# A change to a kernel

A Trainium2 kernel in raw Bass. Each change is traced through the code before it is run; then its result is given, and at the end why.

## The inputs

The reference program's inputs, by name, type and shape:

~~~text
x: float32 [16, 112, 256]
ctx_1024: float32 [16, 375, 256]
L0_attn_Wq: float32 [256, 256]
L0_attn_bq: float32 [256]
L0_attn_Wk: float32 [256, 256]
L0_attn_bk: float32 [256]
L0_attn_Wv: float32 [256, 256]
L0_attn_bv: float32 [256]
L0_attn_Wo: float32 [256, 256]
L0_attn_bo: float32 [256]
L0_attn_relpos_table: float32 [128, 256]
L0_attn_ln_gamma: float32 [256]
L0_attn_ln_beta: float32 [256]
L0_attn_Wrk: float32 [256, 256]
L0_attn_brk: float32 [256]
L0_attn_Wrq: float32 [256, 256]
L0_attn_brq: float32 [256]
L0_xattn_Wq: float32 [256, 256]
L0_xattn_Wk: float32 [256, 256]
L0_xattn_Wv: float32 [256, 256]
L0_xattn_gru_wih: float32 [768, 256]
L0_xattn_gru_whh: float32 [768, 256]
L0_xattn_gru_bih: float32 [768]
L0_xattn_gru_bhh: float32 [768]
L0_xattn_slot_norm_w: float32 [256]
L0_xattn_input_norm_w: float32 [256]
L0_ffn_w_gate: float32 [704, 256]
L0_ffn_w_up: float32 [704, 256]
L0_ffn_w_down: float32 [256, 704]
~~~

## The kernel

This version passes the check below. Parts that the changes do not touch are left out, as marked.

~~~python
from contextlib import ExitStack
import concourse.bass as bass
from concourse import mybir
F32 = mybir.dt.float32
I32 = mybir.dt.int32
ALU = mybir.AluOpType
ACT = mybir.ActivationFunctionType
AX = mybir.AxisListType
P = 128
B, S, D = 16, 112, 256
NH, HD, WIN = 16, 16, 128
M_CTX = 375
I_FF = 704
T = B * S
KT = D // P
HH = NH // 2
BH = B * HH
LN_EPS = 1e-5
NEG = -1.0e30
def decoder_kernel(nc, a, out, debug=None):
    with ExitStack() as ctx:
        ident = ctx.enter_context(nc.sbuf_tensor("ident", [P, P], F32))
        x_tok = ctx.enter_context(nc.sbuf_tensor("x_tok", [S, B, D], F32))
        project_and_attend(nc, a, ident, x_tok)
        if debug == "attn":
            return dump(nc, out, x_tok)
        x_T = ctx.enter_context(nc.sbuf_tensor("x_T1", [P, KT, T], F32))
        w_gu = ctx.enter_context(nc.sbuf_tensor("w_gu", [WR, 2 * WT, D], F32))
        w_dn = ctx.enter_context(nc.sbuf_tensor("w_dn", [P, KT, I_FF], F32))
        with ExitStack() as inner:
            w = SlotWeights(nc, inner)
            join_and_fold(nc, a, ident, x_tok, x_T, w)
            if debug == "join":
                return dump(nc, out, x_tok)
            rounds(nc, a, ident, x_T, w, w_gu, w_dn)
        feed_forward(nc, ident, x_tok, x_T, w_gu, w_dn, out)
def after(eng, sem, count):
    if not (isinstance(count, int) and count <= 0):
        eng.wait_ge(sem, count)
def wait_apart(eng, settled, sem, count):
    if isinstance(count, int):
        after(eng, sem, count)
    else:
        count = eng.to_reg(count)
        eng.wait_ge(*settled)
        eng.wait_ge(sem, count)
def steps(eng, n, body, head=1, tail=0):
    for i in range(head):
        body(i)
    with eng.Fori(head, n - tail) as i:
# ... lines 51 to 53 left out
def by_pairs(eng, step):
    for b in range(4):
        step(b, b % 2)
    with eng.Fori(2, B // 2 - 2) as n:
        step(2 * n, 0)
        step(2 * n + 1, 1)
    for b in range(B - 4, B):
        step(b, b % 2)
def exists(b):
    return not isinstance(b, int) or 0 <= b < B
BLK = 16
QK = 8
EXPONENT = 0x7F800000
SHRINK = 1.0 - 2.0 ** -23
MAGIC = 1.5 * 2.0 ** 22
WR = 88
WT = I_FF // WR
class Quant:
    def __init__(self, sb, name, parts, n):
        self.n, self.parts, self.nb = n, parts, n // BLK
        self.amax = sb(name + "_amax", [parts, self.nb])
        self.scale = sb(name + "_scale", [parts, self.nb])
        self.inv = sb(name + "_inv", [parts, self.nb])
        self.y = sb(name + "_y", [parts, n])
        self.m = sb(name + "_m", [parts, n])
def blocks(t):
# ... lines 80 to 105 stand in the diff
def dump(nc, out, t):
    with nc.semaphore("dump_sem") as s, nc.Block() as block:
        @block.sync
        def _(sp):
            sp.dma_start(out.rearrange("b s d -> s b d"), t[:, :, :]).then_inc(s, 16)
            sp.wait_ge(s, 16)
def project_and_attend(nc, a, ident, o_tok):
    with ExitStack() as ctx:
        def sb(name, shape, dt=F32):
            return ctx.enter_context(nc.sbuf_tensor(name, shape, dt))
        def sem(name):
            return ctx.enter_context(nc.semaphore(name))
        q_scr = nc.dram_tensor("q_scratch", [4, P, T], F32, kind="Internal").ap()
        qk_T = sb("qk_T", [P, 4, T])
        v_tok = sb("v_tok", [S, B, NH, HD + 1])
        rel_T = sb("rel_T", [P, 4, 240])
        head_mask = sb("head_mask", [P, HH])
        project(nc, a, ident, qk_T, v_tok, rel_T, head_mask, q_scr)
        attend(nc, ident, qk_T, v_tok, rel_T, head_mask, q_scr, o_tok)
def project(nc, a, ident, qk_T, v_tok, rel_T, head_mask, q_scr):
    PAIR = 2 * S
    NP = B // 2
    with ExitStack() as ctx:
        def sb(name, shape, dt=F32):
            return ctx.enter_context(nc.sbuf_tensor(name, shape, dt))
        def ps(name, shape):
            return ctx.enter_context(nc.psum_tensor(name, shape, F32))
        def sem(name):
            return ctx.enter_context(nc.semaphore(name))
# ... lines 135 to 149 left out
        tr_ps = ps("tr_ps", [P, 2, 512])
        qk_ps = ps("qk_ps", [P, 4, 512])
        v_ps = ps("v_ps", [P, 2, 512])
# ... lines 153 to 191 left out
        def _(pool):
# ... lines 193 to 198 left out
            pool.affine_select(out=ident[:, :], in_=ident[:, :], compare_op=ALU.not_equal, fill=1.0,
                               base=0, pattern=[[-1, P]], channel_multiplier=1).then_inc(s_id, 1)
            pool.wait_ge(s_mask, 1)
            pool.affine_select(out=head_mask[:, :], in_=head_mask[:, :], compare_op=ALU.is_ge, fill=0.0,
                               base=0, pattern=[[-HD, HH]], channel_multiplier=1).then_inc(s_mask, 1)
            pool.wait_ge(s_mask, 2)
            pool.affine_select(out=head_mask[:, :], in_=head_mask[:, :], compare_op=ALU.is_ge, fill=0.0,
                               base=HD - 1, pattern=[[HD, HH]], channel_multiplier=-1).then_inc(s_mask, 1)
# ... lines 207 to 210 left out
        def _(act):
# ... lines 212 to 233 left out
            def pairs(n):
                for u in range(2):
                    i = 2 * n + u
                    act.wait_ge(s_tr, i + 1)
                    after(act, s_mm, i - 1)
# ... lines 239 to 241 left out
        def _(pe):
# ... lines 243 to 260 left out
            def turn(i, u, count):
                pe.wait_ge(s_x[u], 16 * count)
                after(pe, s_te, i - 1)
# ... lines 264 to 268 left out
            def multiply(i, u):
                pe.wait_ge(s_te, i + 1)
                after(pe, s_qke, i)
# ... lines 272 to 275 left out
                after(pe, s_ve, i)
# ... lines 277 to 292 left out
        def _(dve):
# ... lines 294 to 300 left out
            dve.tensor_scalar(rel_rs[:, :], rel_mv[:, :, 1], LN_EPS, None, ALU.add).then_inc(s_rel, 1)
            dve.wait_ge(s_relp, 1)
            for t in range(2):
                dve.tensor_scalar(rel_tab[:, t], rel_tab[:, t], rel_mv[:, t, 0:1], rel_rs[:, t:t + 1],
                                  ALU.subtract, ALU.mult).then_inc(s_rel, 1)
            dve.wait_ge(s_rel, 7)
            dve.tensor_tensor(rel_tab[:, :, :], rel_tab[:, :, :], ln_gb[:, 0:1].broadcast_to([P, 2, D]), ALU.mult).then_inc(s_rel, 1)
            dve.wait_ge(s_rel, 8)
            dve.tensor_tensor(rel_e[:, :, :], rel_tab[:, :, :], ln_gb[:, 1:2].broadcast_to([P, 2, D]), ALU.add).then_inc(s_rel, 1)
            dve.wait_ge(s_w, 6 * 16)
            dve.wait_ge(s_const, 3)
            def pairs(i):
                dve.wait_ge(s_mm, i + 1)
                dve.tensor_tensor(qk_T[:, :, bass.ds(i * PAIR, PAIR)], qk_ps[:, :, 0:PAIR],
                                  qk_bias[:, :].unsqueeze(2).broadcast_to([P, 4, PAIR]), ALU.add).then_inc(s_qke, 1)
                dve.tensor_tensor(v_tok[:, bass.ds(2 * i, 2), :, 0:HD],
                                  v_ps[0:S, :, 0:D].rearrange("s b (h d) -> s b h d", h=NH),
                                  v_bias[:, :].rearrange("s (o h d) -> s o h d", o=1, h=NH).broadcast_to([S, 2, NH, HD]),
                                  ALU.add).then_inc(s_ve, 1)
            steps(dve, NP, pairs)
def attend(nc, ident, qk_T, v_tok, rel_T, head_mask, q_scr, o_tok):
    NB = 4
    NC = S // NB
    scale = 1.0 / float(3 * HD) ** 0.5
    with ExitStack() as ctx:
        def sb(name, shape, dt=F32):
            return ctx.enter_context(nc.sbuf_tensor(name, shape, dt))
        def ps(name, shape):
            return ctx.enter_context(nc.psum_tensor(name, shape, F32))
        def sem(name):
            return ctx.enter_context(nc.semaphore(name))
# ... lines 332 to 341 left out
        inv = sb("inv", [S, 2, HH])
        big = ps("big", [P, 4, 512])
        pt_ps = ps("pt_ps", [P, 2, 512])
        o_ps = ps("o_ps", [P, 2, 512])
# ... lines 346 to 363 left out
        NT = B
        @block.vector
        def _(dve):
            def spreads(half, base, which):
                src = qk_T[:, 2 * which:2 * which + 2].rearrange("p f (b t) -> p f b t", b=B)[:, half]
                for c in range(NC):
                    g = base + c
                    after(dve, s_rm, g - 3)
                    dve.tensor_tensor(spread[:, c % 4].rearrange("p n (b h) -> p n b h", b=B),
                                      src[:, :, c * NB:(c + 1) * NB].rearrange("p b n -> p n b").unsqueeze(3).broadcast_to([P, NB, B, HH]),
                                      head_mask[:, :].unsqueeze(1).unsqueeze(1).broadcast_to([P, NB, B, HH]),
                                      ALU.mult).then_inc(s_sp, 1)
            def add(t, b, u):
                dve.wait_ge(s_log, t + 1)
                after(dve, s_pt, t - 1)
                dve.tensor_tensor(soft[:, u].rearrange("s (k h) j -> s k h j", k=2),
                                  big[0:S, 2 * u:2 * u + 2, 0:4 * S].rearrange("s k (h j) -> s k h j", h=4),
                                  p2c[:, :, bass.ds(b * HH, HH)].rearrange("s j (k h) -> s k h j", k=2),
                                  ALU.add).then_inc(s_add, 1)
            def row_max(t, u):
                dve.wait_ge(s_add, t + 1)
                dve.tensor_reduce(top[:, u], soft[:, u], AX.X, ALU.max).then_inc(s_max, 1)
            def neg_max(t, u):
                dve.wait_ge(s_max, t + 1)
                after(dve, s_exp, t - 1)
                dve.tensor_scalar(neg_top[:, u], top[:, u], -scale, None, ALU.mult).then_inc(s_neg, 1)
            def norm(t, b, half, u):
                dve.wait_ge(s_pv, t + 1)
                after(dve, s_o, t - 1)
                dve.reciprocal(inv[:, u], o_ps[0:S, u, 0:HH * (HD + 1)].rearrange("s (h d) -> s h d", h=HH)[:, :, HD]).then_inc(s_inv, 1)
                dve.wait_ge(s_inv, t + 1)
                dve.tensor_tensor(o_tok[:, b, bass.ds(half * P, P)].rearrange("s (h d) -> s h d", h=HH),
                                  o_ps[0:S, u, 0:HH * (HD + 1)].rearrange("s (h d) -> s h d", h=HH)[:, :, 0:HD],
                                  inv[:, u].unsqueeze(2).broadcast_to([S, HH, HD]), ALU.mult).then_inc(s_o, 1)
            def half_(half):
# ... lines 399 to 402 left out
                def logits(t, b, u):
                    add(t, b, u)
# ... lines 405 to 423 left out
        def _(act):
            def relative(base, dst, half):
                for c in range(NC):
                    g = base + c
                    act.wait_ge(s_rm, g + 1)
                    act.copy(dst[:, c * NB:(c + 1) * NB].rearrange("s n m -> s (n m)"), big[0:S, c % 4, :]).then_inc(s_re, 1)
            def expo(t, u):
                act.wait_ge(s_neg, t + 1)
                for h in range(HH):
                    ins = act.activation(soft[:, u, h], soft[:, u, h], ACT.Exp, scale=scale, bias=neg_top[:, u, h:h + 1])
                ins.then_inc(s_exp, 1)
            def evac(t, u):
                act.wait_ge(s_pt, t + 1)
                after(act, s_pv, t - 1)
# ... lines 438 to 455 left out
        def _(pool):
# ... lines 457 to 462 left out
            for half in range(2):
                for c in range(NC):
                    pool.wait_ge(s_re, half * 2 * NC + c + 1)
                    pool.affine_select(out=p2c[:, c * NB:(c + 1) * NB], in_=p2c[:, c * NB:(c + 1) * NB],
                                       compare_op=ALU.is_ge, fill=NEG, base=-NB * c,
# ... lines 468 to 475 left out
        def _(sp):
            def rows(t, b, half, u):
                after(sp, s_log, t - 1)
                for dst, f in ((lhs, half), (rhs, 2 + half)):
                    src = q_scr[f].rearrange("(h d) (b t) -> d h b t", d=HD, b=B)[:, :, b]
                    sp.dma_start(dst[S:P, u], src).then_inc(s_rows[u], 16)
# ... lines 482 to 487 left out
        def _(pe):
            def relative(base, which, half):
                for c in range(NC):
                    g = base + c
                    pe.wait_ge(s_sp, g + 1)
                    after(pe, s_re, g - 3)
# ... lines 494 to 499 left out
            def logits(t, u, count):
                pe.wait_ge(s_stage, t + 1)
                pe.wait_ge(s_rows[u], 32 * count)
                after(pe, s_add, t - 1)
# ... lines 504 to 507 left out
            def turn(t, u):
                pe.wait_ge(s_exp, t + 1)
                after(pe, s_pte, t)
# ... lines 511 to 513 left out
            def values(t, b, half, u):
                pe.wait_ge(s_pte, t + 1)
                after(pe, s_o, t - 1)
# ... lines 517 to 546 left out
class SlotWeights:
    def __init__(self, nc, ctx):
        def sb(name, shape):
            return ctx.enter_context(nc.sbuf_tensor(name, shape, F32))
# ... lines 551 to 557 left out
def join_and_fold(nc, a, ident, x_tok, x_T, w):
    NG = 6
    with ExitStack() as ctx:
        def sb(name, shape, dt=F32):
            return ctx.enter_context(nc.sbuf_tensor(name, shape, dt))
        def ps(name, shape):
            return ctx.enter_context(nc.psum_tensor(name, shape, F32))
        def sem(name):
            return ctx.enter_context(nc.semaphore(name))
# ... lines 567 to 588 left out
        f_ps = ps("f_ps", [P, 3, 512])
        ot_ps = ps("ot_ps", [P, 512])
        y_ps = ps("y_ps", [P, 2, 512])
        yt_ps = ps("yt_ps", [P, 512])
# ... lines 593 to 615 left out
        def _(sp):
# ... lines 617 to 622 left out
            with sp.Fori(0, B // 2 - 1) as n:
# ... lines 624 to 627 left out
        def _(pool):
# ... lines 629 to 631 left out
            def stage(b, u):
                wait_apart(pool, (s_c, 2), s_ot, b - 1)
                pool.tensor_copy(o_st[:, u], x_tok[:, b]).then_inc(s_st, 1)
            def finish(b, u):
# ... lines 636 to 638 left out
                pool.tensor_copy(x_tok[:, b], y_n[:, u]).then_inc(s_cp, 1)
# ... lines 640 to 647 left out
            with pool.Fori(1, B // 2 - 1) as n:
                two(n)
            two(B // 2 - 1, last=True)
        @block.scalar
        def _(act):
# ... lines 653 to 666 left out
            for k in range(KT):
                act.wait_ge(s_f, 5 + k)
                act.activation(w.gx[:, k].rearrange("p (n m) -> p n m", n=2), f_ps[:, 0:2, 0:3 * P], ACT.Copy,
                               scale=in_w[:, k:k + 1]).then_inc(s_fe, 1)
            def one(b, u):
                act.wait_ge(s_ot, b + 1)
                after(act, s_y, b - 1)
# ... lines 674 to 685 left out
            with act.Fori(1, B // 2 - 1) as n:
                two(n)
            two(B // 2 - 1, last=True)
        @block.vector
        def _(dve):
            dve.wait_ge(s_fw, 10 * 16)
            dve.tensor_tensor(w.b_rz[:, :], bih[:, 0:4], bhh[:, 0:4], ALU.add).then_inc(s_fb, 1)
            dve.tensor_scalar(w.b_hn[:, :], bhh[:, 4:6], 0.5, None, ALU.mult).then_inc(s_fb, 1)
            dve.tensor_copy(w.b_in[:, :], bih[:, 4:6]).then_inc(s_fb, 1)
            dve.wait_ge(s_fb, 1)
            dve.tensor_scalar(w.b_rz[:, :], w.b_rz[:, :], 0.5, None, ALU.mult).then_inc(s_fb, 1)
            for k in range(KT):
                dve.wait_ge(s_f, 7 + k)
                dve.scalar_tensor_tensor(out=w.scores[:, k], in0=f_ps[:, 2, 0:D], scalar=slot_w[:, k:k + 1],
                                         in1=in_row[:, :], op0=ALU.mult, op1=ALU.mult).then_inc(s_fe, 1)
            dve.wait_ge(s_w, 32)
            def xb(b, u, count):
                dve.wait_ge(s_x[u], 16 * count)
                dve.tensor_tensor(x_in[:, u], x_in[:, u], bo[:, :], ALU.add).then_inc(s_xb, 1)
            def norm(b, u):
                dve.wait_ge(s_xb, b + 1)
                dve.wait_ge(s_y, b + 1)
                dve.tensor_tensor(y[:, u], y_ps[0:S, u, 0:D], x_in[:, u], ALU.add).then_inc(s_ya, 1)
# ... lines 709 to 713 left out
                dve.tensor_scalar(rs[:, u], mv[:, u, 1:2], LN_EPS, None, ALU.add).then_inc(s_var, 1)
                dve.wait_ge(s_rs, b + 1)
                after(dve, s_yt, b - 1)
                after(dve, s_cp, b - 1)
                dve.tensor_scalar(y_n[:, u], y[:, u], mv[:, u, 0:1], rs[:, u], ALU.subtract, ALU.mult).then_inc(s_yn, 1)
# ... lines 719 to 723 left out
            steps(dve, B // 2, two)
        @block.tensor
        def _(pe):
            pe.wait_ge(s_fw, 10 * 16)
            for k in range(KT):
                for i, src in enumerate((wih, whh)):
                    after(pe, s_fe, 2 * k + i)
                    for j in range(NG):
                        mm = pe.transpose(f_ps[:, j // 3, (j % 3) * P:(j % 3 + 1) * P], src[:, j, k * P:(k + 1) * P], ident[:, :])
# ... lines 733 to 748 left out
            def turn_o(b, u):
                pe.wait_ge(s_st, b + 1)
                after(pe, s_ote, b)
# ... lines 752 to 754 left out
            def project_o(b, u):
                pe.wait_ge(s_ote, b + 1)
                after(pe, s_ya, b - 1)
# ... lines 758 to 760 left out
            def turn_y(b, u):
                pe.wait_ge(s_yn, b + 1)
                after(pe, s_yte, b)
# ... lines 764 to 777 left out
            with pe.Fori(1, B // 2 - 1) as n:
                two(n)
            two(B // 2 - 1, last=True)
def rounds(nc, a, ident, x_T, w, w_gu, w_dn):
    GB = 4
    G = B // GB
    GT = GB * S
    MT, MP = 3, M_CTX // 3
    CH = GB
    R = 3
    RMS_EPS = 1e-6
    with ExitStack() as ctx:
        def sb(name, shape, dt=F32):
            return ctx.enter_context(nc.sbuf_tensor(name, shape, dt))
        def ps(name, shape):
            return ctx.enter_context(nc.psum_tensor(name, shape, F32))
        def sem(name):
            return ctx.enter_context(nc.semaphore(name))
# ... lines 796 to 822 left out
        gate = ps("gate_ps", [P, 4, 512])
        sc = ps("score_ps", [P, 2, 512])
        u_ps = ps("update_ps", [P, 2, 512])
# ... lines 826 to 828 left out
        s_qw = sem("weight_quant_chain")
# ... lines 830 to 866 left out
        def all_rounds(eng, one):
            with eng.Fori(0, G // 2) as gg:
# ... lines 869 to 888 left out
        def _(pool):
# ... lines 890 to 892 left out
            def chunk(n, v, k, u):
                wait_apart(pool, (s_k, 2), s_csq, n + 1)
                pool.tensor_scalar(rstd[:, u], ssq[:, u], 1.0 / D, RMS_EPS, ALU.mult, ALU.add).then_inc(s_cvar, 1)
# ... lines 896 to 899 left out
                pool.tensor_tensor(t, t, rstd[:, u].unsqueeze(2).broadcast_to([MP, CH, D]), ALU.mult).then_inc(s_cn, 1)
# ... lines 901 to 904 left out
        def _(act):
            def chunk(n, v, k, u, count):
                act.wait_ge(s_ctx[v], 16 * count)
                after(act, s_crs, n - 1)
                wait_apart(act, (s_k, 2), s_csq, n)
                for i in range(CH):
                    ins = act.activation(junk[:, i], cn[:, v, k * CH + i], ACT.Square, accum_out=ssq[:, u, i:i + 1])
                ins.then_inc(s_csq, 1)
# ... lines 913 to 922 left out
            def one(rd, g, v, r):
# ... lines 924 to 930 left out
                for k in range(KT):
                    act.wait_ge(s_hn, 2 * rd + k + 1)
                    act.activation(hn[:, k], gate[:, 3 if k == 0 else 0, 0:GT], ACT.Identity, scale=0.5,
                                   bias=w.b_hn[:, k:k + 1]).then_inc(s_hne, 1)
                for b in range(GB):
                    act.wait_ge(s_nm, GB * rd + b + 1)
                    for j in range(MT):
                        ins = act.activation(ex[:, b % 2, j], ss[:, b % 2, j], ACT.Exp,
                                             bias=nmx[:, b % 2, j:j + 1], accum_out=sm[:, b % 2, j:j + 1])
                    ins.then_inc(s_ex, 1)
                for k in range(KT):
                    act.wait_ge(s_r, 2 * rd + k + 1)
                    act.activation(tr[:, k], gate[:, 1 + k, 0:GT], ACT.Tanh, scale=0.5, bias=w.b_rz[:, k:k + 1]).then_inc(s_re, 1)
                chunk(rd + 3, 1 - v, r, (3 * v + r + 1) % 2, loads(v))
                for k in range(KT):
                    act.wait_ge(s_xne, 2 * rd + k + 1)
                    act.activation(tn[:, k], tn[:, k], ACT.Tanh, bias=w.b_in[:, k:k + 1]).then_inc(s_n, 1)
                for k in range(KT):
                    act.wait_ge(s_z, 2 * rd + k + 1)
                    act.activation(tz[:, k], sc[:, k, 0:GT], ACT.Tanh, scale=0.5,
                                   bias=w.b_rz[:, 2 + k:3 + k]).then_inc(s_ze, 1)
                turned(rd + 3, 1 - v, r)
            with act.Fori(0, G // 2) as gg:
                def loads(v):
                    return gg + 1 + v
                for c in range(2 * R):
                    one(6 * gg + c, 2 * gg + c // R, c // R, c % R)
        @block.vector
        def _(dve):
            def weight_piece(rd, gg, c):
                if c < 4:
                    q, piece = q_gu, w_gu[:, bass.ds(WT * gg + 2 * c, 2)].rearrange("r t d -> r (t d)")
                else:
                    q, piece = q_dn, w_dn[:, gg, (c - 4) * (I_FF // 2):(c - 3) * (I_FF // 2)]
                dve.wait_ge(s_w, 3 * 16)
                for i in range(QK):
                    quantise(dve, q, piece, s_qw, (QK + 1) * rd, i)
                dve.wait_ge(s_qw, (QK + 1) * rd + QK)
                dve.tensor_tensor(blocks(piece), blocks(q.y[:, :]), over(q.scale, q.parts, q.nb), ALU.mult).then_inc(s_qw, 1)
            def one(rd, g, v, r, gg):
                h = h_of(g)
                dve.wait_ge(s_rt, rd + 1)
                dve.reciprocal(rsb[:, :], rt[:, :]).then_inc(s_rs, 1)
                def softmax(b):
                    n = GB * rd + b
                    u = b % 2
                    dve.wait_ge(s_sc, n + 1)
                    dve.tensor_tensor(ss[:, u], sc[0:MP, u, 0:MT * S].rearrange("m (j s) -> m j s", j=MT),
                                      rsb[0:MP, b * S:(b + 1) * S].unsqueeze(1).broadcast_to([MP, MT, S]), ALU.mult).then_inc(s_ssc, 1)
                    dve.wait_ge(s_ssc, n + 1)
                    dve.tensor_reduce(mx[:, u], ss[:, u], AX.X, ALU.max).then_inc(s_mx, 1)
                    dve.wait_ge(s_mx, n + 1)
                    dve.tensor_scalar(nmx[:, u], mx[:, u], -1.0, None, ALU.mult).then_inc(s_nm, 1)
                def attn(b):
                    n = GB * rd + b
                    u = b % 2
                    dve.wait_ge(s_ex, n + 1)
                    dve.reciprocal(rsm[:, u], sm[:, u]).then_inc(s_rsm, 1)
                    dve.wait_ge(s_rsm, n + 1)
                    dve.tensor_tensor(at[:, u], ex[:, u], rsm[:, u].unsqueeze(2).broadcast_to([MP, MT, S]), ALU.mult).then_inc(s_at, 1)
                def update(b):
                    n = GB * rd + b
                    u = b % 2
                    dve.wait_ge(s_up, n + 1)
                    dve.tensor_scalar(cs[:, u], u_ps[:, u, KT * S:(KT + 1) * S], RMS_EPS, None, ALU.add).then_inc(s_c1, 1)
                    dve.wait_ge(s_c1, n + 1)
                    dve.reciprocal(cs[:, u], cs[:, u]).then_inc(s_c2, 1)
                    dve.wait_ge(s_c2, n + 1)
                    dve.tensor_tensor(up[:, :, b], u_ps[:, u, 0:KT * S].rearrange("p (k s) -> p k s", k=KT),
                                      cs[:, u].unsqueeze(1).broadcast_to([P, KT, S]), ALU.mult).then_inc(s_upe, 1)
# ... lines 1001 to 1014 left out
                for k in range(KT):
                    dve.wait_ge(s_re, 2 * rd + k + 1)
                    dve.wait_ge(s_hne, 2 * rd + k + 1)
                    dve.scalar_tensor_tensor(out=tr[:, k], in0=tr[:, k], scalar=1.0, in1=hn[:, k], op0=ALU.add, op1=ALU.mult).then_inc(s_rh, 1)
                for k in range(KT):
                    dve.wait_ge(s_rh, 2 * rd + k + 1)
                    dve.wait_ge(s_xn, 2 * rd + k + 1)
                    dve.tensor_tensor(tn[:, k], gate[:, 3 if k == 0 else 0, 0:GT], tr[:, k], ALU.add).then_inc(s_xne, 1)
                for k in range(KT):
                    dve.wait_ge(s_n, 2 * rd + k + 1)
                    dve.tensor_tensor(dh[:, k], h[:, k], tn[:, k], ALU.subtract).then_inc(s_d, 1)
                for k in range(KT):
                    dve.wait_ge(s_d, 2 * rd + k + 1)
                    dve.wait_ge(s_ze, 2 * rd + k + 1)
                    dve.scalar_tensor_tensor(out=dh[:, k], in0=tz[:, k], scalar=1.0, in1=dh[:, k], op0=ALU.add, op1=ALU.mult).then_inc(s_zd, 1)
                    dve.wait_ge(s_zd, 2 * rd + k + 1)
                    dve.scalar_tensor_tensor(out=h[:, k], in0=dh[:, k], scalar=0.5, in1=tn[:, k], op0=ALU.mult, op1=ALU.add).then_inc(s_h, 1)
# ... lines 1032 to 1035 left out
        def _(pe):
# ... lines 1037 to 1044 left out
            for k in range(R):
                after(pe, s_cte, 2 * k)
# ... lines 1047 to 1089 left out
                pe.wait_ge(s_cte, 2 * (rd + 3))
                scores(0)
                pe.wait_ge(s_rt, rd + 1)
                scores(1)
                gates(gate[:, 1], w.gh, 0, h, True, False)
                update(0)
                scores(2)
                update(1)
                scores(3)
                gates(gate[:, 2], w.gh, 1, h, True, False)
                update(2)
                update(3)
                pe.wait_ge(s_ssc, GB * (rd + 1))
                for k in range(KT):
                    gates(sc[:, k], w.gh, 2 + k, h, True, False)
                pe.wait_ge(s_upe, GB * (rd + 1))
                gates(gate[:, 1], w.gx, 0, u, False, True).then_inc(s_r, 1)
                gates(gate[:, 2], w.gx, 1, u, False, True).then_inc(s_r, 1)
                pe.wait_ge(s_hne, 2 * (rd + 1))
                gates(gate[:, 3], w.gx, 4, u, True, True).then_inc(s_xn, 1)
                gates(gate[:, 0], w.gx, 5, u, True, True).then_inc(s_xn, 1)
                for k in range(KT):
                    gates(sc[:, k], w.gx, 2 + k, u, False, True).then_inc(s_z, 1)
                turn(rd + 3, 1 - v, r)
            all_rounds(pe, one)
def feed_forward(nc, ident, x_tok, x_T, w_gu, w_dn, out):
# ... lines 1116 to 1121 stand in the diff
            return ctx.enter_context(nc.sbuf_tensor(name, shape, dt))
        def ps(name, shape):
            return ctx.enter_context(nc.psum_tensor(name, shape, F32))
        def sem(name):
            return ctx.enter_context(nc.semaphore(name))
        wgu_T = sb("wgu_T", [P, KT, N2])
        wdn_T = sb("wdn_T", [P, IT, D])
        nhalf = sb("ffn_neg_half", [S, 1])
        qx = [Quant(sb, f"q_x{i}", S, D) for i in range(2)]
        qh = [Quant(sb, f"q_h{i}", S, I_FF) for i in range(2)]
        st = sb("slots_T_staged", [P, 2, KT, S])
        y2 = sb("y2", [S, 2, D])
        stat2 = sb("stat2", [S, 2, 6])
        mv2 = sb("mv2", [S, 2, 2])
        rs2 = sb("rs2", [S, 2, 1])
        xq = sb("xq", [S, 2, D])
        xq_T = sb("xq_T", [P, 2, KT, S])
        sg = sb("silu_gate", [S, 2, I_FF])
        hh = sb("hidden", [S, 2, I_FF])
        hq = sb("hq", [S, 2, I_FF])
        hq_T = sb("hq_T", [P, 2, IT, S])
        y3 = sb("y3", [S, 2, D])
        stat3 = sb("stat3", [S, 2, 6])
        mv3 = sb("mv3", [S, 2, 2])
# ... lines 1146 to 1155 stand in the diff
        s_st = sem("slots_staged")
        s_ts = sem("slots_transposed")
        s_y2 = sem("y2_chain")
        s_v2 = sem("var2_ready")
        s_p2 = sem("rstd2_ready")
        s_x2 = sem("x2_ready")
        s_qx = sem("x_quant_chain")
        s_xq = sem("xq_ready")
        s_tx = sem("xq_transposed")
        s_xe = sem("xq_T_ready")
        s_gu = sem("gate_up_multiplied")
        s_sg = sem("silu_ready")
        s_hh = sem("hidden_ready")
        s_qh = sem("hidden_quant_chain")
        s_hq = sem("hq_ready")
        s_th = sem("hq_transposed")
        s_he = sem("hq_T_ready")
        s_dn = sem("down_multiplied")
        s_y3 = sem("y3_chain")
        s_v3 = sem("var3_ready")
        s_p3 = sem("rstd3_ready")
        s_o = sem("out_ready")
        s_out = [sem(f"out_stored_{i}") for i in range(2)]
        block = ctx.enter_context(nc.Block())
        @block.sync
        def _(sp):
            def two(n):
                for u in range(2):
                    b = 2 * n + u
                    sp.wait_ge(s_o, b + 1)
                    sp.dma_start(out[b], o_st[:, u]).then_inc(s_out[u], 16)
            with sp.Fori(0, B // 2) as n:
                two(n)
            for u in range(2):
                sp.wait_ge(s_out[u], 16 * (B // 2))
        @block.gpsimd
        def _(pool):
            pool.memset(nhalf[:, :], -0.5).then_inc(s_c, 1)
            pool.wait_ge(s_c, 1)
            def pow2(b, u):
                pool.wait_ge(s_v2, b + 1)
                pool.tensor_tensor(rs2[:, u], rs2[:, u], nhalf[:, :], ALU.pow).then_inc(s_p2, 1)
            def pow3(b, u):
# ... lines 1199 to 1208 stand in the diff
            for b in range(2):
                pow2(b, b)
                scale_x(b, b)
# ... lines 1212 to 1224 stand in the diff
            def stage(b, u):
                wait_apart(act, (s_c, 1), s_ts, b - 1)
                act.copy(st[:, u], x_T[:, :, bass.ds(b * S, S)]).then_inc(s_st, 1)
            def xq_out(b, u):
                act.wait_ge(s_tx, b + 1)
                after(act, s_gu, b - 1)
                act.copy(xq_T[:, u].rearrange("p k s -> p (k s)"), xq_ps[:, 0:KT * S]).then_inc(s_xe, 1)
            def silu(b, u):
                act.wait_ge(s_gu, b + 1)
                after(act, s_hh, b - 1)
                act.activation(sg[:, u, 0:512], gu_ps[0:S, 0, :], ACT.Silu)
                act.activation(sg[:, u, 512:I_FF], gu_ps[0:S, 1, 0:I_FF - 512], ACT.Silu).then_inc(s_sg, 1)
            def hq_out(b, u):
                act.wait_ge(s_th, b + 1)
                after(act, s_dn, b - 1)
                act.copy(hq_T[:, u, 0:4].rearrange("p t s -> p (t s)"), hq_ps[:, 0, 0:4 * S])
                act.copy(hq_T[:, u, 4], hq_ps[:, 1, 0:S])
                act.copy(hq_T[0:LAST, u, 5], hq_ps[0:LAST, 1, S:2 * S]).then_inc(s_he, 1)
            stage(0, 0)
            stage(1, 1)
            for i in range(2):
                for k in range(KT):
                    for half in range(2):
                        n = (i * KT + k) * 2 + half
                        act.wait_ge(s_wt, n + 1)
                        act.copy(wgu_T[:, k, i * I_FF + half * 4 * WR:i * I_FF + (half + 1) * 4 * WR],
                                 hq_ps[:, half, 0:4 * WR]).then_inc(s_we, 1)
            for t in range(IT):
                h = P if t < IT - 1 else LAST
                act.wait_ge(s_wt, 8 + t + 1)
                act.copy(wdn_T[0:h, t], hq_ps[0:h, t % 2, 0:D]).then_inc(s_we, 1)
            xq_out(0, 0)
            stage(2, 0)
            def step(b, u):
                silu(b, u)
                if exists(b + 3):
                    stage(b + 3, 1 - u)
                if exists(b - 1):
                    hq_out(b - 1, 1 - u)
                if exists(b + 1):
                    xq_out(b + 1, 1 - u)
            by_pairs(act, step)
            hq_out(B - 1, 1)
        @block.vector
        def _(dve):
            def start(i, b, u, s_in, y, sums, s_y, stat, mv, rs, s_v):
                if i == 0:
                    dve.wait_ge(s_in, b + 1)
                    dve.tensor_tensor(y[:, u], sums[0:S, 0:D], x_tok[:, b], ALU.add).then_inc(s_y, 1)
                elif i == 1:
                    dve.wait_ge(s_y, 3 * b + 1)
                    dve.bn_stats(stat[:, u], y[:, u]).then_inc(s_y, 1)
                elif i == 2:
                    wait_apart(dve, (s_ts, 1), s_y, 3 * b + 2)
                    dve.bn_aggr(mv[:, u], stat[:, u]).then_inc(s_y, 1)
                else:
                    dve.wait_ge(s_y, 3 * b + 3)
                    dve.tensor_scalar(rs[:, u], mv[:, u, 1:2], LN_EPS, None, ALU.add).then_inc(s_v, 1)
# ... lines 1283 to 1289 stand in the diff
                wait_apart(dve, (s_ts, 1), s_x2, b + 1)
                after(dve, s_xq, b - 1)
            def quant_x(i, b, u):
                quantise(dve, qx[u], x_tok[:, b], s_qx, QK * b, i)
            def hidden(b, u):
                dve.wait_ge(s_sg, b + 1)
                dve.tensor_tensor(hh[:, u, 0:1024 - I_FF], sg[:, u, 0:1024 - I_FF], gu_ps[0:S, 1, I_FF - 512:512], ALU.mult)
                dve.tensor_tensor(hh[:, u, 1024 - I_FF:I_FF], sg[:, u, 1024 - I_FF:I_FF], gu_ps[0:S, 2, 0:N2 - 1024], ALU.mult).then_inc(s_hh, 1)
            def quant_h(i, b, u):
                if i == 0:
                    dve.wait_ge(s_hh, b + 1)
                    after(dve, s_hq, b - 1)
                quantise(dve, qh[u], hh[:, u], s_qh, QK * b, i)
            def end3(b, u):
                dve.wait_ge(s_p3, b + 1)
                if isinstance(b, int):
                    after(dve, s_out[u], 16 * (b // 2))
                else:
                    dve.wait_ge(s_out[u], (b - u) * 8)
                dve.tensor_scalar(o_st[:, u], y3[:, u], mv3[:, u, 0:1], rs3[:, u], ALU.subtract, ALU.mult).then_inc(s_o, 1)
            for b in range(2):
# ... lines 1311 to 1317 stand in the diff
            def step(b, u):
# ... lines 1319 to 1340 stand in the diff
                pe.wait_ge(s_st, b + 1)
                after(pe, s_y2, 3 * (b - 1) + 1 if not isinstance(b, int) or b else 0)
                for k in range(KT):
                    mm = pe.transpose(s_ps[0:S, k * P:(k + 1) * P], st[:, u, k], ident[:, :])
                mm.then_inc(s_ts, 1)
            def turn_x(b, u):
                pe.wait_ge(s_xq, b + 1)
                after(pe, s_xe, b)
                for k in range(KT):
                    mm = pe.transpose(xq_ps[:, k * S:(k + 1) * S], xq[:, u, k * P:(k + 1) * P], ident[0:S, 0:S])
                mm.then_inc(s_tx, 1)
            def gate_up(b, u):
                pe.wait_ge(s_xe, b + 1)
                after(pe, s_hh, b)
                for i, (lo, hi) in enumerate(PIECES):
                    for k in range(KT):
                        mm = pe.matmul(gu_ps[0:S, i, 0:hi - lo], xq_T[:, u, k], wgu_T[:, k, lo:hi], start=(k == 0), stop=(k == KT - 1))
                mm.then_inc(s_gu, 1)
            def turn_h(b, u):
                pe.wait_ge(s_hq, b + 1)
                after(pe, s_he, b)
                for t in range(IT):
                    h = P if t < IT - 1 else LAST
                    mm = pe.transpose(hq_ps[0:h, t // 4, (t % 4) * S:(t % 4 + 1) * S], hq[:, u, t * P:t * P + h], ident[0:S, 0:S])
# ... lines 1365 to 1374 stand in the diff
                for k in range(KT):
                    for half in range(2):
                        n = (i * KT + k) * 2 + half
                        after(pe, s_we, n - 1)
                        for t in range(4):
                            mm = pe.transpose(hq_ps[:, half, t * WR:(t + 1) * WR],
                                              w_gu[:, i * WT + half * 4 + t, k * P:(k + 1) * P], ident[0:WR, 0:WR])
                        mm.then_inc(s_wt, 1)
            for t in range(IT):
                h = P if t < IT - 1 else LAST
                pe.wait_ge(s_we, 8 + t - 1)
                for k in range(KT):
# ... lines 1387 to 1394 stand in the diff
                    turn_s(b + 2, u)
                if exists(b - 1):
                    turn_h(b - 1, 1 - u)
                    down(b - 1, 1 - u)
                if exists(b + 1):
                    turn_x(b + 1, 1 - u)
            by_pairs(pe, step)
            turn_h(B - 1, 1)
            down(B - 1, 1)
_NAMES = {"x": "x", "ctx": "ctx_1024", "relpos": "L0_attn_relpos_table",
          "w_gate": "L0_ffn_w_gate", "w_up": "L0_ffn_w_up", "w_down": "L0_ffn_w_down"}
_NAMES |= {n: f"L0_attn_{n}" for n in ("Wq", "Wk", "Wv", "Wo", "bq", "bk", "bv", "bo", "ln_gamma", "ln_beta",
                                       "Wrk", "brk", "Wrq", "brq")}
_NAMES |= {"x" + n: f"L0_xattn_{n}" for n in ("Wq", "Wk", "Wv", "gru_wih", "gru_whh", "gru_bih", "gru_bhh",
                                              "slot_norm_w", "input_norm_w")}
_COLUMNS = ("bq", "bk", "brk", "brq", "xgru_bih", "xgru_bhh", "xslot_norm_w", "xinput_norm_w")
def kernel(**inputs):
    import numpy as _np
    import concourse.bacc as _bacc
    from concourse import mybir as _mybir
    from concourse.bass_utils import run_bass_kernel_spmd as _run
    given = {short: _np.ascontiguousarray(inputs[name]) for short, name in _NAMES.items()}
    given["relpos_rev"] = _np.ascontiguousarray(given["relpos"][::-1])
    given["in_row"] = given["xinput_norm_w"]
    for name in _COLUMNS:
        given[name] = _np.ascontiguousarray(given[name].reshape(-1, P).T)
# ... lines 1421 to 1424 left out
    out = nc.dram_tensor("out_0_dram", (B, S, D), _mybir.dt.float32, kind="ExternalOutput").ap()
# ... lines 1426 to 1428 left out
~~~

## The check

Each version is built for the chip and then run in the instruction-level simulator with its race detector on. The run must end, and the outputs must be finite and agree with the reference within bounds. A version can fail by a data race, a semaphore race, a deadlock, NaN or inf, wrong values, a read of memory that it has not written, or a refusal by the build. The simulator fills memory that was never written with NaN and refuses most reads of bytes that still belong to an earlier tile. The race detector takes semaphore waits and drains, with what follows from them, as order. Queue order serves between TensorE's matmuls and transposes, except in the row-tile case below; on another engine it does not order a compute instruction's write after an earlier compute instruction's read, whatever the distance. It also counts as data races, when nothing orders them, two engines on one PSUM bank and 32-partition quadrant, reads included; two matmuls from different row tiles of one tiling mode into one bank and quadrant; and two Pool instructions in which different Q7 cores both read or both write the same 16 partitions, the cores being counted from each operand's start partition. A wait on an engine's compute instruction covers its earlier compute instructions. Most reads of SBUF or PSUM bytes last written under another tensor's name are refused, padding included.

## Change 1, to the kernel above

~~~diff
--- before.py
+++ after.py
@@ -80,26 +80,26 @@
     return t.rearrange("p (n k) -> p n k", k=BLK)
 def over(t, parts, nb):
     return t[:, :].unsqueeze(2).broadcast_to([parts, nb, BLK])
-def quantise(dve, q, src, chain, base, i):
+def quantise(eng, q, src, chain, base, i):
     if i:
-        dve.wait_ge(chain, base + i)
+        eng.wait_ge(chain, base + i)
     if i == 0:
-        ins = dve.tensor_reduce(q.amax[:, :], blocks(src), AX.X, ALU.max, apply_absolute_value=True)
+        ins = eng.tensor_reduce(q.amax[:, :], blocks(src), AX.X, ALU.max, apply_absolute_value=True)
     elif i == 1:
-        ins = dve.tensor_scalar(q.scale[:, :], q.amax[:, :], 1.0 / 6.0, 1e-12, ALU.mult, ALU.max)
+        ins = eng.tensor_scalar(q.scale[:, :], q.amax[:, :], 1.0 / 6.0, 1e-12, ALU.mult, ALU.max)
     elif i == 2:
-        ins = dve.reciprocal(q.inv[:, :], q.scale[:, :])
+        ins = eng.reciprocal(q.inv[:, :], q.scale[:, :])
     elif i == 3:
-        ins = dve.scalar_tensor_tensor(out=blocks(q.y[:, :]), in0=blocks(src), scalar=SHRINK, in1=over(q.inv, q.parts, q.nb),
+        ins = eng.scalar_tensor_tensor(out=blocks(q.y[:, :]), in0=blocks(src), scalar=SHRINK, in1=over(q.inv, q.parts, q.nb),
                                        op0=ALU.mult, op1=ALU.mult)
     elif i == 4:
-        ins = dve.tensor_scalar(q.m[:, :].bitcast(I32), q.y[:, :].bitcast(I32), EXPONENT, None, ALU.bitwise_and)
+        ins = eng.tensor_scalar(q.m[:, :].bitcast(I32), q.y[:, :].bitcast(I32), EXPONENT, None, ALU.bitwise_and)
     elif i == 5:
-        ins = dve.tensor_scalar(q.m[:, :], q.m[:, :], 1.0, MAGIC, ALU.max, ALU.mult)
+        ins = eng.tensor_scalar(q.m[:, :], q.m[:, :], 1.0, MAGIC, ALU.max, ALU.mult)
     elif i == 6:
-        ins = dve.tensor_tensor(q.y[:, :], q.y[:, :], q.m[:, :], ALU.add)
+        ins = eng.tensor_tensor(q.y[:, :], q.y[:, :], q.m[:, :], ALU.add)
     else:
-        ins = dve.tensor_tensor(q.y[:, :], q.y[:, :], q.m[:, :], ALU.subtract)
+        ins = eng.tensor_tensor(q.y[:, :], q.y[:, :], q.m[:, :], ALU.subtract)
     ins.then_inc(chain, 1)
 def row(v, parts):
     return v.rearrange("(o n) -> o n", o=1).broadcast_to([parts, v.shape[0]])
@@ -1116,6 +1116,7 @@
     IT = -(-I_FF // P)
     LAST = I_FF - (IT - 1) * P
     N2 = 2 * I_FF
+    X_STEPS, H_STEPS = 6, 7
     PIECES = [(0, 512), (512, 1024), (1024, N2)]
     with ExitStack() as ctx:
         def sb(name, shape, dt=F32):
@@ -1146,10 +1147,10 @@
         rs3 = sb("rs3", [S, 2, 1])
         o_st = sb("out_staged", [S, 2, D])
         s_ps = ps("slots_ps", [P, 512])
-        xq_ps = ps("xq_ps", [P, 512])
         gu_ps = ps("gu_ps", [P, 3, 512])
         hq_ps = ps("hq_ps", [P, 2, 512])
-        dn_ps = ps("dn_ps", [P, 512])
+        xq_ps = hq_ps[:, 1, 2 * S:2 * S + KT * S]
+        dn_ps = ps("dn_ps", [P, 2, 512])
         s_c = sem("ffn_constants")
         s_wt = sem("weights_transposed")
         s_we = sem("weights_T_ready")
@@ -1199,10 +1200,14 @@
                 pool.wait_ge(s_v3, b + 1)
                 pool.tensor_tensor(rs3[:, u], rs3[:, u], nhalf[:, :], ALU.pow).then_inc(s_p3, 1)
             def scale_x(b, u):
+                for i in range(X_STEPS, QK):
+                    quantise(pool, qx[u], None, s_qx, QK * b, i)
                 pool.wait_ge(s_qx, QK * (b + 1))
                 after(pool, s_tx, b - 1)
                 pool.tensor_tensor(blocks(xq[:, u]), blocks(qx[u].y[:, :]), over(qx[u].scale, S, qx[u].nb), ALU.mult).then_inc(s_xq, 1)
             def scale_h(b, u):
+                for i in range(H_STEPS, QK):
+                    quantise(pool, qh[u], None, s_qh, QK * b, i)
                 pool.wait_ge(s_qh, QK * (b + 1))
                 after(pool, s_th, b - 1)
                 pool.tensor_tensor(blocks(hq[:, u]), blocks(qh[u].y[:, :]), over(qh[u].scale, S, qh[u].nb), ALU.mult).then_inc(s_hq, 1)
@@ -1212,13 +1217,14 @@
             pow2(2, 0)
             def step(b, u):
                 scale_h(b, u)
+                if exists(b + 3):
+                    pow2(b + 3, 1 - u)
+                if exists(b - 2):
+                    pow3(b - 2, u)
                 if exists(b + 2):
                     scale_x(b + 2, u)
-                if exists(b + 3):
-                    pow2(b + 3, 1 - u)
-                if exists(b - 1):
-                    pow3(b - 1, 1 - u)
             by_pairs(pool, step)
+            pow3(B - 2, 0)
             pow3(B - 1, 1)
         @block.scalar
         def _(act):
@@ -1283,7 +1289,7 @@
             def start2(i, b, u):
                 start(i, b, u, s_ts, y2, s_ps, s_y2, stat2, mv2, rs2, s_v2)
             def start3(i, b, u):
-                start(i, b, u, s_dn, y3, dn_ps, s_y3, stat3, mv3, rs3, s_v3)
+                start(i, b, u, s_dn, y3, dn_ps[:, u], s_y3, stat3, mv3, rs3, s_v3)
             def end2(b, u):
                 dve.wait_ge(s_p2, b + 1)
                 dve.tensor_scalar(x_tok[:, b], y2[:, u], mv2[:, u, 0:1], rs2[:, u], ALU.subtract, ALU.mult).then_inc(s_x2, 1)
@@ -1311,7 +1317,7 @@
                 for i in range(4):
                     start2(i, b, b)
                 end2(b, b)
-                for i in range(QK):
+                for i in range(X_STEPS):
                     quant_x(i, b, b)
             for i in range(4):
                 start2(i, 2, 0)
@@ -1319,22 +1325,24 @@
                 hidden(b, u)
                 if exists(b + 2):
                     end2(b + 2, u)
-                if exists(b - 2):
-                    end3(b - 2, u)
+                if exists(b - 3):
+                    end3(b - 3, 1 - u)
                 for i in range(QK):
-                    quant_h(i, b, u)
-                    if exists(b + 2):
+                    if i < H_STEPS:
+                        quant_h(i, b, u)
+                    if exists(b + 2) and i < X_STEPS:
                         quant_x(i, b + 2, u)
                 for i in range(4):
                     if exists(b + 3):
                         start2(i, b + 3, 1 - u)
-                    if exists(b - 1):
-                        start3(i, b - 1, 1 - u)
+                    if exists(b - 2):
+                        start3(i, b - 2, u)
             by_pairs(dve, step)
-            end3(B - 2, 0)
-            for i in range(4):
-                start3(i, B - 1, 1)
-            end3(B - 1, 1)
+            end3(B - 3, 1)
+            for b in (B - 2, B - 1):
+                for i in range(4):
+                    start3(i, b, b % 2)
+                end3(b, b % 2)
         @block.tensor
         def _(pe):
             def turn_s(b, u):
@@ -1365,10 +1373,10 @@
                 mm.then_inc(s_th, 1)
             def down(b, u):
                 pe.wait_ge(s_he, b + 1)
-                after(pe, s_y3, 3 * (b - 1) + 1 if not isinstance(b, int) or b else 0)
+                after(pe, s_y3, 3 * (b - 2) + 1 if exists(b - 2) else 0)
                 for t in range(IT):
                     h = P if t < IT - 1 else LAST
-                    mm = pe.matmul(dn_ps[0:S, 0:D], hq_T[0:h, u, t], wdn_T[0:h, t], start=(t == 0), stop=(t == IT - 1))
+                    mm = pe.matmul(dn_ps[0:S, u, 0:D], hq_T[0:h, u, t], wdn_T[0:h, t], start=(t == 0), stop=(t == IT - 1))
                 mm.then_inc(s_dn, 1)
             turn_s(0, 0)
             for i in range(2):
@@ -1387,8 +1395,8 @@
                     mm = pe.transpose(hq_ps[0:h, t % 2, k * P:(k + 1) * P], w_dn[:, k, t * P:t * P + h], ident[:, :])
                 mm.then_inc(s_wt, 1)
             turn_s(1, 1)
+            pe.wait_ge(s_we, 8 + IT)
             turn_x(0, 0)
-            pe.wait_ge(s_we, 8 + IT)
             def step(b, u):
                 gate_up(b, u)
                 if exists(b + 2):
~~~

### Trace

1. The diff, hunk by hunk.
- `quantise`: `dve` renamed `eng`.
- `X_STEPS, H_STEPS = 6, 7`.
- PSUM: `xq_ps` becomes the view `hq_ps[:, 1, 224:448]`; `dn_ps` grows to two banks.
- Pool `scale_x` runs quantise steps 6 and 7 on `qx[u]` (`s_qx`); `scale_h` runs step 7 on `qh[u]` (`s_qh`).
- Pool `step` reordered: `scale_h(b)`, `pow2(b+3)`, `pow3(b-2)`, `scale_x(b+2)`; a tail `pow3(B-2)` added.
- `start3` reads `dn_ps[:, u]`.
- Vector prologue runs 6 x steps.
- Vector `step`: `end3(b-3)`, 7 h steps, 6 x steps, `start3(b-2)`; a new tail.
- `down` waits `s_y3 >= 3(b-2)+1` and writes `dn_ps[0:S, u]`.
- `pe.wait_ge(s_we, 8 + IT)` moves ahead of `turn_x(0, 0)`.

2. Space and operands. Banks: `s_ps` 1, `gu_ps` 3, `hq_ps` 2, `dn_ps` 2, total 8 of 8. Pool steps 6 and 7 are `tensor_tensor` add and subtract on `q.y`, `q.m`, both SBUF fp32 starting at partition 0, so each Q7 core keeps its own partitions. `src=None` is unused for i = 6, 7. Each Pool step waits `chain >= base + i`. `sums[0:S, 0:D]` on `dn_ps[:, u]` is [112, 256].

3. Bank 1 of `hq_ps`, now shared. `turn_h` writes columns 0:224 (t = 4, 5); `turn_x` writes 224:448. The Trainium skill, "PSUM — Partial Sum Buffer", states that two engines on one bank and quadrant collide even at disjoint columns, so every TensorE write needs order against every ScalarE read.
- TensorE order: `turn_x(0)`, then per step `gate_up(b)`, `turn_s(b+2)`, `turn_h(b-1)`, `down(b-1)`, `turn_x(b+1)`.
- `turn_x(0)` against the weight copies: `s_we >= 14` (8 + IT, IT = 6) covers all 14.
- `turn_x(b+1)` against `hq_out(b-1)`: `down(b-1)` waits `s_he >= b`. In step 0 no `hq_out` exists yet.
- `turn_h(b-1)` against `xq_out(b)`: `gate_up(b)` waits `s_xe >= b+1`.
- `xq_out(b+1)` waits `s_tx >= b+2`, which covers the earlier `turn_h(b-1)`. The next write, `turn_h(b)`, follows `gate_up(b+1)`, which waits `s_xe >= b+2`.
- `hq_out(b-1)` waits `s_th >= b`; the next write `turn_x(b+1)` is behind `s_he >= b`.
- Tail `turn_h(15)`: `after(pe, s_he, 15)` and `gate_up(15)`'s `s_xe >= 16`.
The shared bank is ordered on every trip.

4. `dn_ps`. `down(b)` writes bank u, last read by `start3(0, b-2)`, whose increment is `s_y3 = 3(b-2)+1`; b = 2 waits 1. `down(b)` runs in TensorE step b+1 and needs Vector step b's `start3(b-2)`, which needs only `down(b-2)`. No cycle. `start3(b)` runs in order b = 0..13 in steps 2..15, then 14 and 15, so the `s_y3`, `s_v3` and `s_p3` counts stay in b order.

5. Chain `s_qx` now has two incrementing engines. Vector makes 6 per b, Pool 2. The count means what the waits assume only if Vector's step 0 for b+1 comes after Pool's steps 6 and 7 for b. `quantise` has `if i:` before its wait, so step 0 waits on no chain value. The guard printed above `quant_x` is `wait_apart(dve, (s_ts, 1), s_x2, b + 1)` and `after(dve, s_xq, b - 1)`, at the end of `end2`.

6. Prologue, b = 0 then b = 1.
- b = 0: Vector steps 0..5 take `s_qx` to 6. Pool, after `pow2(0)`, waits `s_qx >= 6`, runs step 6 (7), waits `>= 7`, runs step 7 (8), waits `>= 8`, writes `xq`, `s_xq` = 1.
- b = 1 on Vector: `end2(1)` waits `s_p2 >= 2`. Pool's loop is `pow2(b, b)` then `scale_x(b, b)`, so `pow2(1)` is issued after `scale_x(0)` passed `pool.wait_ge(s_qx, 8)`. Vector's increment to 9 therefore follows both Pool increments. The prologue closes through `s_p2`.

7. Step 0 on `s_qx`. Vector `end2(2)` waits `s_p2 >= 3`, from `pow2(2, 0)`, issued after `scale_x(1)` waited `s_qx >= 16`. Closed for b = 2.

8. Step 1 on `s_qx`. Vector runs `end2(3)`, then `quant_x(0, 3)`.
- `end2(3)` waits `s_p2 >= 4`, from `pow2(3)`. In the new Pool step 0 the order is `scale_h(0)`, `pow2(3)`, `scale_x(2)`, so `pow2(3)` comes before `scale_x(2)` and says nothing about it.
- `after(dve, s_xq, 2)` covers `scale_x(1)` only.
- `hidden(1)` waits `s_sg >= 2`, from `gate_up(1)`, from `turn_x(1)`, which waits `s_xq >= 2`. TensorE's `turn_x(2)`, which waits `s_xq >= 3`, comes later in step 1.
- `quant_h(0, 1)` precedes it with `s_hh >= 2` and `after(dve, s_hq, 0)`, which emits nothing. It increments `s_qh` with no chain wait.
- The loop then issues `quant_x(0, 3)` with no chain wait.
After Vector's step 0, `s_qx` = 22. Pool's `wait_ge(s_qx, 23)` before step 7 of b = 2 can be met by its own step 6 or by Vector's `quant_x(0, 3)`; likewise `wait_ge(s_qx, 24)`. Nothing orders the two incrementers.

9. Chain `s_qh`. Vector step 0 takes it to 7. Pool `scale_h(0)` waits `>= 7`, runs step 7 (8), waits `>= 8`. Is Vector's `quant_h(0, 1)` ordered after that? In step 1 `end2(3)` comes first and waits `s_p2 >= 4`; `pow2(3)` follows `scale_h(0)`'s wait on 8. Closed while `b + 2` exists. In step 14 there is no `end2`, and `end3(11)` waits `s_p3 >= 12` from Pool step 13's `pow3(11)`, issued after `scale_h(13)`. Step 15 closes the same way with `pow3(12)`. This chain holds.

10. Could timing keep the counts right in step 8? Vector's `start2(i, 3)` in step 0 follows `quant_x(5, 2)`. Pool runs `pow2(3)` once `s_v2 >= 4`, then at once passes `s_qx >= 22` and starts step 6 of b = 2. Vector, released by that same `pow2(3)`, runs `end2(3)`, `quant_h(0, 1)` and `quant_x(0, 3)`, provided `hidden(1)` is done. Both streams start from one event, so the increments to 23, 24 and 25 may interleave. Whatever the timing, the missing order is structural. If Vector's increment wins, Pool's step 7 also reads `qx[0].y` before step 6 completes, a data race that follows from the misread count.

11. Remaining places. `end3(b-3, 1-u)` waits `s_p3 >= b-2`, from Pool step b-1. `rs3[:, u]` is rewritten by `start3(b-2)` after `end3(b-3)` on the other slot and after `end3(b-4)` a step earlier, with `s_xq` and `s_y3` waits between; lines of `start` chain through `s_y3`, and order to `end3(b-4)`'s read depends on a later waited Vector instruction, given by the `s_qh` waits on Vector steps issued after it. Pool step b needs `s_v2` and `s_v3` from the end of Vector step b, and Vector step b+1 needs only those Pool results; no cycle appears.

12. Weighing. The PSUM changes, the `s_qh` chain and the reordered tails close. The first fault is on `s_qx` at b = 2 to 3: Pool's waits for 23 and 24 can be met by Vector's unordered `quant_x(0, 3)` increment, and the pattern repeats each trip. The data race on `qx[u].y` is only a possible consequence. The forecast is a semaphore race.

Verdict before the run: it fails with a semaphore race (chance of passing: 7 in 100).

### Result

The version failed with a semaphore race.

~~~text
SemaphoreRace: Pool (I-6188) waits for semaphore $209 x_quant_chain >= 23, which can be met by Pool (I-6186) (incremented it to 23) and also by DVE (I-6660) (incremented it to 24): on hardware the wait may pass after either.
~~~

## Trying a fix

Step 8 of the trace found this. In the message, 23 is the count Pool waits for before quantise step 7 of b = 2, and 24 is what DVE's `quant_x(0, 3)` reaches. That step needs order after Pool's steps 6 and 7 for b = 2. `quant_x` is the place, since `end3` and `quant_h(0, b)` then need not wait.

~~~diff
--- before.py
+++ after.py
@@ -1297,4 +1297,6 @@
                 after(dve, s_xq, b - 1)
             def quant_x(i, b, u):
+                if i == 0:
+                    after(dve, s_qx, QK * b)
                 quantise(dve, qx[u], x_tok[:, b], s_qx, QK * b, i)
             def hidden(b, u):
~~~

Before b = 3, Vector waits for `s_qx` >= 24: six of its own increments and two of Pool's per b. Its increment to 25 then follows every increment that Pool's waits for 23 and 24 count. No cycle appears: `scale_x(b + 2)` needs Vector work up to step b, and the new wait stands in step b + 1. `s_qh` is already closed through `s_p2` and `s_p3`. What remains is a hidden race in left-out lines, or trouble from one more register count. Chance of passing: 87 in 100.

The patched version passed the check.

The run confirms that the added wait closes the race and that no other fault follows in the check; the patched version was not run on a chip. It cures the fault and keeps the change whole. The count alone needs this order: neighbouring b use different `qx` slots, so `quant_x(0, b + 3)` gives up its overlap with Pool's steps 6 and 7 of b + 2. A separate Pool semaphore would keep that overlap.

## Why change 1 failed

The rule comes from the message: a wait that two unordered increments can meet is a race. An uncounted increment is safe once it is ordered after the wait, or after the increments that the wait counted. In the original kernel Vector alone incremented `s_qx`, so its own queue kept the count in sequence.

On a chip the wait could pass early. The exposed reads are Pool after Pool on the same core's partitions, and the Trainium skill, "GPSIMD Engine Reference", states stale reads of partitions that a different core wrote. Harm is unsettled (not run).

The trace in hindsight. Step 8 decided it, with the real cause. Two clauses are false. Step 4 says that `start3(b-2)` "needs only `down(b-2)`"; in Vector's queue `start2(0, b+3)` stands before it and waits for `turn_s(b+3)`, which is in TensorE step b+1 but ahead of `down(b)`, so no cycle follows. Step 11 says "Vector step b+1 needs only those Pool results"; it also waits for `s_xq >= b+2` in `end2(b+3)` and `s_hq >= b` in `quant_h`, both from Pool step b-1, and its chain waits on `s_qx` and `s_qh` count Pool step b's own increments. None of these needs Vector step b+1, so no cycle follows. Step 10's open timing is settled for this run: Pool's increment came before Vector's, and the race was reported regardless. The patched version leaves the PSUM layout, the step order and the shared `s_qh` chain as the change made them, and it passed, which bears out steps 3 and 9 and step 4's conclusion.

To carry over. When the last steps of a counted chain move to another engine but still increment the same semaphore, check that the first engine's next increment is ordered after them, or after the waits that it could meet, on every trip, including after a reordering of the second engine's step. The first step of a chain, which waits on no chain value, is the one to test.
